# A change to a kernel

A Trainium2 kernel in raw Bass. Each change is traced through the code before it is run; then its result is given, and at the end why.

## The inputs

From the reference program:

~~~python
kernel_name = 'mk_prb_d2_jaxref_r8_0c3c84'
~~~

The reference program's inputs, by name, type and shape:

~~~text
L0_attn_x: float32 [8, 512, 128]
L0_attn_Q: float32 [64, 128, 16]
L0_attn_K: float32 [64, 128, 16]
L0_attn_V: float32 [64, 128, 16]
L0_attn_W: float32 [128, 64, 16]
L0_ffn_router_weight: float32 [32, 128]
L0_ffn_e_score_bias: float32 [32]
L0_ffn_gate_up_proj: float32 [32, 128, 128]
L0_ffn_down_proj: float32 [32, 128, 64]
L0_ffn_shared_gate_w: float32 [128, 128]
L0_ffn_shared_up_w: float32 [128, 128]
L0_ffn_shared_down_w: float32 [128, 128]
L1_attn_norm_w: float32 [128]
L1_attn_Wq: float32 [128, 128]
L1_attn_Wk: float32 [128, 64]
L1_attn_Wv: float32 [128, 64]
L1_attn_Wo: float32 [128, 128]
L1_attn_gate: float32 []
L1_attn_log_temperature: float32 []
L1_ffn_qweights: int32 [6, 128, 128]
L1_ffn_scales: float32 [6, 128, 8]
L1_ffn_biases: float32 [6, 128]
L1_ffn_lora_a: float32 [6, 32, 128]
L1_ffn_lora_b: float32 [6, 128, 32]
L1_ffn_ln_gamma: float32 [3, 128]
L1_ffn_ln_beta: float32 [3, 128]
~~~

## The kernel

This version passes the check below. Parts that the changes do not touch are left out, as marked.

~~~python
from contextlib import ExitStack
import concourse.bass as bass
from concourse import mybir
F32 = mybir.dt.float32
F32R = mybir.dt.float32r
BF16 = mybir.dt.bfloat16
I32 = mybir.dt.int32
U32 = mybir.dt.uint32
ACT = mybir.ActivationFunctionType
ALU = mybir.AluOpType
AX = mybir.AxisListType.X
P = 128
B, T, D = 8, 512, 128
TILES = T // P
H0, DQ = 16, 64
PAIRS = H0 // 2
E, I, TOPK = 32, 64, 6
UNITS = 1 + E // 2
H1, KV1, HD1 = 4, 2, 32
# ... lines 20 to 31 left out
G = 4
ROUNDS0 = B * PAIRS
# ... lines 34 to 37 left out
NCH = len(CHUNKS)
SCORE_BANK = [0, 2, 4]
SCORE_COL = {3: 0, 2: 0, 0: 384, 1: 0}
TURNS = 5
VHALVES = H0 * DQ // 512
FILLS = TILES * VHALVES
RROWS = 3
# ... lines 45 to 61 left out
def build(nc, a, out_dram):
    with ExitStack() as ctx:
# ... lines 64 to 67 left out
        x_all = sb("x_all", [P, B, TILES, D])
# ... lines 69 to 74 left out
        pt1 = sb("pt1", [P, 2, TILES, TILES, P])
# ... lines 76 to 88 left out
        wo1 = sb("wo1", [P, D])
# ... lines 90 to 97 left out
        ident = sb("ident", [P, P])
# ... lines 99 to 118 left out
        rrow = sb("rrow", [P, RROWS, T])
        pt = sb("pt", [P, 2, TILES, TILES, P])
# ... lines 121 to 133 left out
        spread = crow[:, 0, :].rearrange("p (t d) -> p t d", d=D)
# ... lines 135 to 139 left out
        ss1 = sb("ss1", [P, G, TILES * (H1 + KV1)])
        rn1 = sb("rn1", [P, G, TILES * (H1 + KV1)])
        with ExitStack() as first:
            gu_hi = first.enter_context(nc.sbuf_tensor("gu_hi", [P, UNITS, 2 * P], F32R))
            with ExitStack() as raw:
                gu_raw = raw.enter_context(nc.sbuf_tensor("gu_raw", [P, UNITS, 2 * P], F32))
            gu_lo = first.enter_context(nc.sbuf_tensor("gu_lo", [P, UNITS, 2 * P], F32R))
# ... lines 147 to 150 left out
        flat_pt = pt[:, :, :, :, :].rearrange("p h j t q -> p (h j t q)")
        flat_yt = yt[:, :, :].rearrange("p n t -> p (n t)")
        flat_crow = crow[:, :, :].rearrange("p n t -> p (n t)")
        flat_rrow = rrow[:, :, :].rearrange("p n t -> p (n t)")
# ... lines 155 to 163 left out
        xn1 = [rows(room[g][:, 0:T]) for g in range(G)]
        ht = [room[g][:, T:2 * T] for g in range(G)]
        gt = [room[g][:, 2 * T:3 * T] for g in range(G)]
        zn = [rows(room[g][:, 3 * T:4 * T]) for g in range(G)]
        qkv1 = [rows(room[g][:, 4 * T:6 * T]) for g in range(G)]
        kn1 = [rows(room[g][:, 6 * T:7 * T]) for g in range(G)]
        y1t = [room[g][:, 7 * T:8 * T] for g in range(G)]
        QK = (H1 + KV1) * HD1
        sq1 = [rows(room[g][:, 6 * T:6 * T + TILES * QK]) for g in range(G)]
        psum = ctx.enter_context(nc.psum_tensor("psum", [P, 8, 512], F32))
        bank = [psum[:, i, :] for i in range(8)]
        TURN_BANK0 = [7, 2, 3, 5, 4]
        TURN_BANK0_FIRST = [6, 2, 3, 5, 4]
# ... lines 177 to 182 stand in the diff
        SUMS = bank[5]
        ACC = bank[7]
        def rows_bank(b):
            return bank[7]
        WEIGHTS_BANK = bank[6]
        UNIT_BANKS = [bank[0:2], bank[2:4]]
        def qk_banks(n):
            if n < ROUNDS0 and n % PAIRS < 3:
                return [(bank[4], bank[5]), (bank[6], bank[5]), (bank[7], bank[6])][n % PAIRS]
            if n >= ROUNDS0 and (n - ROUNDS0) % G == 1:
                return bank[4], bank[5]
            return bank[6], bank[7]
        def logits_bank(b):
# ... lines 196 to 203 stand in the diff
        wqkv_loaded = [sem(f"wqkv_loaded{i}") for i in range(3)]
        router_loaded = sem("router_loaded")
        gu_loaded = sem("gu_loaded")
        lora_loaded = sem("lora_loaded")
        w1_loaded = sem("w1_loaded")
        w1_taken = sem("w1_taken")
        w_loaded = sem("w_loaded")
        ident_ready = sem("ident_ready")
# ... lines 212 to 253 left out
        exp1_done = [[sem(f"exp1_done{c}{h}") for h in range(2)] for c in range(NCH)]
        turned1 = [sem(f"turned1_{s}") for s in range(TURNS)]
        pt1_ready = [sem(f"pt1_ready{s}") for s in range(TURNS)]
        spread_ready = sem("spread_ready")
        sums_turned = sem("sums_turned")
        rrow_ready = sem("rrow_ready")
# ... lines 260 to 263 left out
        y_divided = sem("y_divided")
        y_done = sem("y_done")
        y_ready = sem("y_ready")
# ... lines 267 to 280 left out
        rows_done = sem("rows_done")
        rows_ready = sem("rows_ready")
# ... lines 283 to 319 left out
        GROUPS = B // G
# ... lines 321 to 347 left out
        def _(sp):
            def load_x(b):
                sp.dma_start(x_all[:, b, :, :], x_v[b, :, :, :]).then_inc(x_loaded[b], 16)
# ... lines 351 to 376 left out
            def spread_sums0(b, p):
                n = b * PAIRS + p
                if n >= RROWS:
                    sp.wait_ge(y_divided, n - RROWS + 1)
                for h in range(2):
                    sp.dma_start(rrow[h * DQ:(h + 1) * DQ, n % RROWS, :], sums[b, p, h, :].partition_broadcast(DQ)).then_inc(rrow0_loaded[n % RROWS], 16)
            for b in range(B):
# ... lines 384 to 389 left out
                for u in range(2, UNITS):
# ... lines 391 to 394 left out
                    if b == 0:
                        sp.wait_ge(y_done, PAIRS)
                        if u == 2:
                            for dst, src in lora_loads:
                                sp.dma_start(dst, src).then_inc(lora_loaded, 16)
                if b == 0:
                    sp.wait_ge(hm_ready, UNITS - 1)
                    sp.wait_ge(y_divided, PAIRS)
                    for dst, src in w1_loads:
                        sp.dma_start(dst, src).then_inc(w1_loaded, 16)
                    sp.wait_ge(lin_ready, 1)
            for b in range(B - 1):
# ... lines 407 to 413 stand in the diff
        @block.gpsimd
        def _(pool):
            setup = Chain(pool, pool_setup, 0)
            pool.memset(mhalf[:, :], -0.5).then_inc(pool_setup, 1)
            setup.n += 1
            setup.step(pool.memset(ident[:, :], 0.0))
            pool.affine_select(out=ident[:, :], in_=ident[:, :], compare_op=ALU.not_equal, fill=1.0, base=0,
                               pattern=[[-1, P]], channel_multiplier=1).then_inc(ident_ready, 1)
            def inv_sqrt0(b):
                s = slice(b * TILES, (b + 1) * TILES)
                pool.wait_ge(var_ready, b + 2)
                pool.tensor_tensor(rstd[:, s], var[:, s], mhalf[:, s], ALU.pow).then_inc(rstd_ready, 1)
            def causal_pieces(later, hide, k):
                for h in range(P // k):
                    rows_h = slice(h * k, (h + 1) * k)
# ... lines 429 to 434 left out
            for half in range(2):
                s = slice(half * TILES // 2, (half + 1) * TILES // 2)
                pool.wait_ge(var_ready, half + 1)
# ... lines 438 to 440 left out
            def spread_sums1(n):
                pool.wait_ge(rinv_ready, ROUNDS0 + 2 * n + 2)
                if n:
                    pool.wait_ge(sums_turned, n)
                heads = rinv1[:, :].rearrange("p (h t) -> p t h", h=H1)
                pool.tensor_copy(spread[:, :, :].rearrange("p t (h m) -> p t h m", h=H1),
                                 heads.unsqueeze(3).to_broadcast([P, TILES, H1, HD1])).then_inc(spread_ready, 1)
            def divide_pair(b, p):
                n = b * PAIRS + p
                pool.wait_ge(rrow0_loaded[n % RROWS], 32 * (n // RROWS + 1))
                pool.wait_ge(y_ready, n + 1)
                pool.tensor_tensor(yt[:, p, :], yt[:, p, :], rrow[:, n % RROWS, :], ALU.mult).then_inc(y_divided, 1)
# ... lines 453 to 480 left out
            def second_layer_weights():
# ... lines 482 to 487 left out
                pool.tensor_tensor(lin[:, :, :], lin[:, :, :], wf, ALU.add).then_inc(lin_ready, 1)
# ... lines 489 to 510 left out
            for q in range(GROUPS):
                n0 = q * G
                def inv_sqrt(k, g):
# ... lines 514 to 516 left out
                    pool.tensor_tensor(nmr[:, s], nmean[:, s], rstd[:, s], ALU.mult).then_inc(nmr_ready, 1)
                def add_rows1(g):
                    pool.wait_ge(tr1_done[g], q + 1)
                    pool.tensor_tensor(xn1[g], xn1[g], x_all[:, n0 + g, :, :], ALU.add).then_inc(xr_ready[g], 1)
                def inv_norms(g, half):
                    c = slice(half * TILES // 2 * (H1 + KV1), (half + 1) * TILES // 2 * (H1 + KV1))
                    pool.wait_ge(ss1_ready, n0 + g + 1)
                    pool.tensor_tensor(rn1[:, g, c], ss1[:, g, c], mhalf[:, 0:TILES // 2 * (H1 + KV1)], ALU.pow).then_inc(rn1_ready, 1)
# ... lines 525 to 572 left out
                for g in range(G):
# ... lines 574 to 576 left out
                    if g < G - 1:
                        pool.wait_ge(rrow_ready, n0 + g + 1)
                        pool.wait_ge(y_ready, copied1(n0 + g + 1))
                        pool.tensor_tensor(y1t[g], y1t[g], rrow[:, 0, :], ALU.mult).then_inc(y_divided, 1)
        @block.scalar
        def _(act):
# ... lines 583 to 586 left out
            def high_wqkv(i):
                ab, pairs = WQKV_PIECES[i]
                act.wait_ge(wqkv_loaded[i], 16)
                act.activation(wqkv_hi[:, ab, pairs, :], wqkv_raw[:, ab, pairs, :], ACT.Copy).then_inc(wqkv_hi_ready, 1)
            high_wqkv(0)
            for half in range(2):
                c = slice(half * T // 2, (half + 1) * T // 2)
                act.wait_ge(tr_done, half + 1)
                act.activation(xt_hi[:, 0, c], bank[4 + half][:, 0:T // 2], ACT.Copy).then_inc(xt_hi_ready, 1)
            act.wait_ge(router_loaded, 32)
            act.activation(rw_hi, rw_raw, ACT.Copy).then_inc(rw_hi_ready, 1)
            high_wqkv(1)
            def split_gu(k):
                u = GU_PIECES[k]
                act.wait_ge(gu_loaded, 16)
                act.activation(gu_hi[:, u, :], gu_raw[:, u, :], ACT.Copy).then_inc(gu_hi_ready, 1)
            def second_layer_weights():
                act.wait_ge(w_loaded, W_LOADS)
                act.activation(wqkv1[:, :], wqkv1[:, :], ACT.Copy, scale=norm_w[:, 0:1])
                act.activation(wo1[:, :], wo1[:, :], ACT.Copy, scale=gate1[:, 0:1]).then_inc(act_setup, 1)
                act.wait_ge(lora_done, 1)
                act.activation(lora[:, 0:512], bank[4], ACT.Copy).then_inc(lora_taken, 1)
                act.activation(lora[:, 512:NLIN * D], bank[5][:, 0:NLIN * D - 512], ACT.Copy).then_inc(lora_taken, 1)
# ... lines 610 to 612 left out
            def copy_xt(b):
                act.wait_ge(tr_done, b + 2)
                act.activation(xt_hi[:, b % 2, :], bank[4], ACT.Copy).then_inc(xt_hi_ready, 1)
# ... lines 616 to 631 left out
            def take_values(b, fills):
                for f in fills:
                    t, half = f // VHALVES, f % VHALVES
                    act.wait_ge(v_done, b * FILLS + f + 1)
                    act.activation(v_all[:, t, half * 512:(half + 1) * 512], bank[4 + f % 2], ACT.Copy).then_inc(v_taken, 1)
            def round_q(n, scale):
                act.wait_ge(qk_done, n * 2 + 1)
                act.activation(qk_hi[:, n % 2, 0, :], qk_banks(n)[0], ACT.Copy, scale=scale).then_inc(qk_hi_ready, 1)
            def round_k(n):
                act.wait_ge(qk_done, n * 2 + 2)
                act.activation(qk_hi[:, n % 2, 1, :], qk_banks(n)[1], ACT.Copy).then_inc(qk_hi_ready, 1)
            def take_tile1(rnd):
                act.wait_ge(turned, turn_count(rnd, 4))
                act.activation(pt[:, :, 0:2, 1, :], turn_bank(rnd, 4).rearrange("p (h j q) -> p h j q", h=2, q=P), ACT.Copy).then_inc(pt4_ready, 1)
            def exps1(k, c, h):
# ... lines 647 to 649 left out
                if c == 0 and k >= 2:
                    act.wait_ge(rinv_ready, ROUNDS0 + k - 1)
# ... lines 652 to 655 left out
                last.then_inc(exp1_done[c][h], 1)
            def take_tile1_1(k):
                act.wait_ge(turned1[4], k + 1)
                act.activation(turned_rows1(k)[:, :, 0:2, 1, :], turn_bank1(k, 4).rearrange("p (h j q) -> p h j q", h=2, q=P), ACT.Copy).then_inc(pt1_ready[4], 1)
            def take_sums1(n):
                act.wait_ge(sums_turned, n + 1)
                act.wait_ge(y_divided, ROUNDS0 + n)
                act.activation(rrow[:, 0, :], SUMS, ACT.Copy).then_inc(rrow_ready, 1)
            def take_sums0(b):
                act.wait_ge(rinv0_turned, b + 1)
                act.activation(rinv0_rows, SUMS[0:PAIRS * 2 * TILES, 0:P], ACT.Copy).then_inc(rinv0_copied, 1)
            def copy_y(n):
                act.wait_ge(y_done, n + 1)
                act.activation(yt[:, n % PAIRS, :], bank[6], ACT.Copy).then_inc(y_ready, 1)
            def high_part(n, u):
# ... lines 671 to 676 left out
                act.activation(hm_hi[u % 3], sg[u % 3], ACT.Copy).then_inc(hi_ready, 1)
            def copy_acc(b):
                act.wait_ge(acc_done, b + 1)
                act.activation(acc_cols, ACC, ACT.Copy).then_inc(acc_copied, 1)
# ... lines 681 to 685 left out
            def copy_combt(b):
                act.wait_ge(combt_done, b + 1)
                act.activation(combt, WEIGHTS_BANK[:, 0:P], ACT.Copy).then_inc(combt_ready, 1)
            def first_layer(b):
# ... lines 690 to 693 left out
                for p in range(PAIRS):
# ... lines 695 to 716 left out
                    if b == 0 and p >= PAIRS - len(DOWN_PIECES):
                        u = DOWN_PIECES[p - PAIRS + len(DOWN_PIECES)]
                        act.wait_ge(w_loaded, W_LOADS)
                        act.activation(down_hi[:, u, :], down_raw[:, u, :], ACT.Copy).then_inc(down_hi_ready, 1)
                    if b == 0 and p < len(GU_PIECES):
                        split_gu(p)
                    if b == 0 and p == len(GU_PIECES):
                        act.wait_ge(w_loaded, W_LOADS)
                        act.activation(w_out0[:, :, :], w_out0[:, :, :], ACT.Copy, scale=OUT0).then_inc(act_setup, 1)
                for u in range(UNITS):
# ... lines 727 to 729 left out
                    if b == B - 1:
                        if u in ROWS1_AFTER:
                            act.wait_ge(y_done, ROUNDS0)
# ... lines 733 to 749 left out
            def take_ht(q, g, first=0):
                act.wait_ge(tr1_done[g], q + 1)
                act.activation(ht[g], bank[first + g], ACT.Copy).then_inc(ht_ready[g], 1)
            def norm_rows1(n0, g):
                act.wait_ge(x1_rstd_ready, n0 + g + 1)
                for t in range(TILES):
                    k = (n0 + g) * TILES + t
                    last = act.activation(xn1[g][:, t, :], x_all[:, n0 + g, t, :], ACT.Identity, scale=rstd[:, k:k + 1], bias=nmr[:, k:k + 1])
                last.then_inc(row1_ready[g], 1)
# ... lines 759 to 765 left out
            for q in range(GROUPS):
# ... lines 767 to 826 left out
                def copy_y1(g):
                    act.wait_ge(y_done, ROUNDS0 + n0 + g + 1)
                    act.activation(y1t[g], bank[6], ACT.Copy).then_inc(y_ready, 1)
                exps1(2 * n0, 0, 0)
                exps1(2 * n0, 0, 1)
                round_q(ROUNDS0 + n0 + 1, 1.0)
                round_k(ROUNDS0 + n0 + 1)
                for g in range(G):
                    ka = 2 * (n0 + g)
                    kb = ka + 1
                    if g:
                        take_tile1_1(ka - 1)
                        if g + 1 < G:
                            round_k(ROUNDS0 + n0 + g + 1)
# ... lines 841 to 844 left out
                    exps1(kb, 0, 1)
                    exps1(kb, 0, 0)
# ... lines 847 to 850 left out
                    exps1(kb, 1, 0)
                    exps1(kb, 1, 1)
                    exps1(kb, 2, 0)
                    exps1(kb, 2, 1)
                    if g + 1 < G:
                        exps1(kb + 1, 0, 0)
                        exps1(kb + 1, 0, 1)
                    if g + 2 < G:
                        round_q(ROUNDS0 + n0 + g + 2, 1.0)
                take_tile1_1(2 * (n0 + G) - 1)
# ... lines 861 to 866 stand in the diff
        @block.vector
        def _(dve):
            chain = Chain(dve, dve_chain, 0)
            def stats0(b):
                dve.wait_ge(x_loaded[b], 16)
                for t in range(TILES):
                    last = dve.bn_stats(stats[:, b * TILES + t, :], x_all[:, b, t, :])
                chain.step(last)
            def variances0(b):
                s = slice(b * TILES, (b + 1) * TILES)
# ... lines 877 to 879 left out
                dve.tensor_scalar(var[:, s], mv[:, s, 1], EPS, None, ALU.add).then_inc(var_ready, 1)
            def norm_tile(b, t, dst):
                return dve.tensor_scalar(dst[:, t, :], x_all[:, b, t, :], mv_b[:, b, t, 0:1], rstd_b[:, b, t:t + 1], ALU.subtract, ALU.mult)
# ... lines 883 to 903 left out
            def take_logits(b):
# ... lines 905 to 909 left out
                dve.tensor_tensor(rl[:, :, :], rl[:, :, :], lg[:, :, 0, :], ALU.add).then_inc(logits_taken, 1)
                dve.wait_ge(logits_taken, b + 1)
                chain.step(dve.tensor_reduce(sm, rl[:, :, :], AX, ALU.max, negate=True))
                dve.tensor_tensor(rl[:, :, :], rl[:, :, :], over_experts(sm), ALU.add).then_inc(rl_ready, 1)
# ... lines 914 to 936 left out
            def route_divide():
                chain.step(dve.reciprocal(ri, sm))
                dve.tensor_tensor(comb_et, comb[:, :, :], over_experts(ri), ALU.mult).then_inc(comb_ready, 1)
# ... lines 940 to 954 left out
            def rest_q(n, scale):
                dve.wait_ge(qk_hi_ready, n * 2 + 1)
                dve.scalar_tensor_tensor(qk_lo[:, n % 2, 0, :], qk_banks(n)[0], scale, qk_hi[:, n % 2, 0, :].bitcast(F32),
                                         ALU.mult, ALU.subtract).then_inc(qk_lo_ready, 1)
# ... lines 959 to 961 left out
            def take_turned(rnd, steps):
                for s in steps:
                    dve.wait_ge(turned, turn_count(rnd, s))
                    dve.tensor_copy(pt[:, s % 2, :, 3 - s // 2, :], turn_bank(rnd, s).rearrange("p (j q) -> p j q", q=P)).then_inc(pt_ready, 1)
# ... lines 966 to 976 left out
            def take_turned1(k, steps):
                for s in steps:
                    dve.wait_ge(turned1[s], k + 1)
                    dve.tensor_copy(turned_rows1(k)[:, s % 2, :, 3 - s // 2, :], turn_bank1(k, s).rearrange("p (j q) -> p j q", q=P)).then_inc(pt1_ready[s], 1)
# ... lines 981 to 986 left out
            def invert_sums1(k):
                if k % 2 == 0 and k:
                    dve.wait_ge(spread_ready, k // 2)
                for c in range(NCH):
                    for h in range(2):
                        dve.wait_ge(exp1_done[c][h], k + 1)
                dve.reciprocal(rinv1[:, k % 2 * 2 * TILES:(k % 2 + 1) * 2 * TILES], rsum[:, k % 2, :]).then_inc(rinv_ready, 1)
            def first_variances(half):
# ... lines 995 to 998 left out
                dve.tensor_scalar(var[:, s], mv[:, s, 1], EPS, None, ALU.add).then_inc(var_ready, 1)
# ... lines 1000 to 1004 left out
            for half in range(2):
                c = slice(half * T // 2, (half + 1) * T // 2)
                dve.wait_ge(xt_hi_ready, half + 1)
                dve.tensor_tensor(xt_lo[:, 0, c], bank[4 + half][:, 0:T // 2], xt_hi[:, 0, c].bitcast(F32), ALU.subtract).then_inc(xt_lo_ready, 1)
# ... lines 1009 to 1015 left out
            def gate(n, u):
                dve.wait_ge(silu_done, n + 1)
                dve.tensor_tensor(sg[u % 3], sg[u % 3], UNIT_BANKS[u % 2][1], ALU.mult).then_inc(su_done, 1)
# ... lines 1019 to 1021 left out
            def hidden(b, u):
# ... lines 1023 to 1025 left out
                dve.tensor_tensor(sg[u % 3], sg[u % 3], crow[:, m % CROWS, :], ALU.mult).then_inc(hm_ready, 1)
            def add_rows(b):
                dve.wait_ge(acc_turned, b + 1)
                x = x_all[:, b, :, :].rearrange("p t d -> p (t d)")
                dve.tensor_tensor(x, x, rows_bank(b), ALU.add).then_inc(x1_ready, 1)
# ... lines 1031 to 1074 left out
            def row_stats(b, src, out_sem):
# ... lines 1076 to 1083 left out
                dve.tensor_scalar(var[:, s], mv[:, s, 1], EPS, None, ALU.add).then_inc(out_sem, 1)
            def norm_rows1(n0, g):
                dve.wait_ge(x1_rstd_ready, n0 + g + 1)
                for t in range(TILES):
                    k = (n0 + g) * TILES + t
                    last = dve.tensor_scalar(xn1[g][:, t, :], x_all[:, n0 + g, t, :], mv[:, k, 0:1], rstd[:, k:k + 1], ALU.subtract, ALU.mult)
                last.then_inc(row1_ready[g], 1)
# ... lines 1091 to 1098 left out
            for q in range(GROUPS):
# ... lines 1100 to 1105 left out
                def add_hidden(k, g):
                    dve.wait_ge(f_done, (q * (BLOCKS - 1) + k) * G + g + 1)
                    dve.scalar_tensor_tensor(ht[g], bank[g], bias_col[:, 2 * k + 1:2 * k + 2], ht[g], ALU.add, ALU.add).then_inc(h_ready, 1)
                def take_ffn(g):
# ... lines 1110 to 1112 left out
                    dve.tensor_tensor(x, x, bank[g], ALU.add).then_inc(ffn_ready, 1)
# ... lines 1114 to 1134 left out
                rest_k(ROUNDS0 + n0)
# ... lines 1136 to 1145 left out
                rest_q(ROUNDS0 + n0 + 1, 1.0)
                rest_k(ROUNDS0 + n0 + 1)
                def add_attention(g, n0=n0):
                    dve.wait_ge(rows_done, n0 + g + 1)
                    dve.tensor_tensor(x_all[:, n0 + g, :, :].rearrange("p t d -> p (t d)"), rows1_bank(g), xn1[g].rearrange("p t d -> p (t d)"),
                                      ALU.add).then_inc(rows_ready, 1)
                for g in range(G):
                    ka = 2 * (n0 + g)
                    kb = ka + 1
                    if g:
                        take_turned1(ka - 1, [2])
                        if g + 1 < G:
                            rest_q(ROUNDS0 + n0 + g + 1, 1.0)
                        row_maxima1(ka, 1)
                    row_maxima1(ka, 2)
                    if g == 0:
                        take_turned1(ka, [1, 0])
                    elif g + 1 < G:
                        rest_k(ROUNDS0 + n0 + g + 1)
                    row_maxima1(kb, 0)
                    if g:
                        take_turned1(ka, [1, 0])
                    take_turned1(ka, [2, 3] if g else [3, 2])
                    invert_sums1(ka)
# ... lines 1170 to 1175 stand in the diff
                        dve.wait_ge(rows_ready, n0 + 1)
                        norm_rows1(n0 + G, 0)
                    if g:
                        add_attention(g - 1)
                    elif q == 0:
                        add_rows(B - 1)
                    take_turned1(kb, [1])
                    invert_sums1(kb)
                    take_turned1(kb, [3])
                    if q == 0 and 0 < g < G - 1:
# ... lines 1186 to 1206 stand in the diff
                    stats1(q + 1, 0, 0)
                dve.wait_ge(y_done, ROUNDS0 + n0 + G)
                dve.wait_ge(rrow_ready, n0 + G)
                dve.tensor_tensor(y1t[G - 1], bank[6], rrow[:, 0, :], ALU.mult).then_inc(y_divided, 1)
                if q + 1 < GROUPS:
                    stats1(q + 1, 0, 1)
                add_attention(G - 1)
                if q + 1 < GROUPS:
                    dve.wait_ge(rows_ready, n0 + G)
                    norm_rows1(n0 + G, G - 1)
                    stats1(q + 1, 0, 2)
        @block.tensor
        def _(pe):
            mm = nc.tensor.matmul
            K = dict(skip_group_check=True)
            def transpose_rows(dst, src):
                for t in range(TILES):
                    last = nc.tensor.transpose(dst[:, t * P:(t + 1) * P], src[:, t, :], ident[:, :])
                return last
            pe.wait_ge(ident_ready, 1)
            def keep_at_work(times):
                for _ in range(times):
                    mm(bank[0][:, 0:P], ident[:, :], ident[:, :], start=True, stop=True)
            keep_at_work(WARM)
            def add_lora():
                pe.wait_ge(lora_loaded, 16 * len(lora_loads))
                o = psum[:, 4:6, :].rearrange("p b n -> p (b n)")
                for i in range(NLIN):
                    last = mm(o[:, i * D:(i + 1) * D], la[:, i, :], lb[:, i, :], start=True, stop=True)
# ... lines 1236 to 1241 left out
            def project_values(b, fills):
                for f in fills:
                    t, half = f // VHALVES, f % VHALVES
# ... lines 1245 to 1254 left out
            def score_products(rnd, c, masked=False):
                hi, lo = qk_hi[:, rnd % 2, :, :], qk_lo[:, rnd % 2, :, :]
# ... lines 1257 to 1274 left out
            def product1(k, c, t, part):
                hi, lo = qk_hi[:, k // 2 % 2, :, :], qk_lo[:, k // 2 % 2, :, :]
# ... lines 1277 to 1297 left out
            def turn1(k, s):
                blocks(turn_bank1(k, s), s).then_inc(turned1[s], 1)
# ... lines 1300 to 1309 left out
            def turn_sums1(n):
                pe.wait_ge(spread_ready, n + 1)
                transpose_rows(SUMS, spread).then_inc(sums_turned, 1)
            def turn_sums0(b):
                pe.wait_ge(rinv_ready, (b + 1) * PAIRS)
                pe.wait_ge(pt_ready, (b + 1) * PAIRS * (TURNS - 1))
                nc.tensor.transpose(SUMS[0:PAIRS * 2 * TILES, 0:P], rinv0[:, :], ident[:, :]).then_inc(rinv0_turned, 1)
            def weigh_values(Y, heads, m):
                for k in range(TILES):
                    first = max(k, 1)
# ... lines 1320 to 1326 left out
                last.then_inc(y_done, 1)
            def weigh_pair(n):
                p = n % PAIRS
                pe.wait_ge(pt4_ready, n + 1)
                pe.wait_ge(pt_ready, (n + 1) * (TURNS - 1))
# ... lines 1332 to 1341 left out
            def unit_down(b, u):
# ... lines 1343 to 1349 left out
                split_matmul(nc, ACC, (down_hi[:, u, :], down_lo[:, u, :]), (hm_hi[u % 3], hm_lo[u % 3]), u == 0, False, **K).then_inc(down_done, 1)
            def project_out(b, i):
                pe.wait_ge(y_divided, b * PAIRS + 2 * i + 2)
# ... lines 1353 to 1360 left out
            def turn_rows(q, g, first=0):
                pe.wait_ge(row1_ready[g], q + 1)
                transpose_rows(bank[first + g], xn1[g]).then_inc(tr1_done[g], 1)
# ... lines 1364 to 1385 left out
            def turn_weights(b):
                pe.wait_ge(comb_ready, b + 1)
                nc.tensor.transpose(WEIGHTS_BANK[:, 0:P], rexp[:, :, :].rearrange("p t e -> p (t e)"), ident[:, :]).then_inc(combt_done, 1)
# ... lines 1389 to 1391 left out
            def score_group(n):
                p = n % PAIRS
                if p:
                    pe.wait_ge(pt_ready, (n - 1) * (TURNS - 1) + 3)
# ... lines 1396 to 1408 left out
                if p:
                    pe.wait_ge(pt_ready, n * (TURNS - 1))
# ... lines 1411 to 1415 left out
            def slot(n):
# ... lines 1417 to 1434 left out
                if p < PAIRS - 2:
                    if p:
                        pe.wait_ge(y_ready, n)
# ... lines 1438 to 1440 left out
                    pe.wait_ge(pt_ready, n * (TURNS - 1) + 1)
                    project_qk(n + 2, [1])
                else:
                    pe.wait_ge(y_ready, n)
                    turn_weights(b)
                    if b:
                        pe.wait_ge(pt_ready, n * (TURNS - 1) + 1)
# ... lines 1448 to 1469 left out
            def units(b):
# ... lines 1471 to 1477 left out
                pe.wait_ge(pt_ready, n * (TURNS - 1) + 3)
                project_unit(b, 1)
                pe.wait_ge(y_ready, n)
                weigh_pair(n)
                turn_sums0(b)
                for u in range(2, UNITS):
                    project_unit(b, u)
                    if b < B - 1:
# ... lines 1486 to 1489 left out
                        if u == QK_AFTER:
                            pe.wait_ge(y_ready, n + 1)
# ... lines 1492 to 1498 left out
                    elif u in TURN1_AFTER:
# ... lines 1500 to 1502 left out
                        if g == 2:
                            pe.wait_ge(y_ready, ROUNDS0)
# ... lines 1505 to 1525 left out
            def lin_in(q, k, g):
                if k:
                    pe.wait_ge(h_ready, (q * (BLOCKS - 1) + k - 1) * G + g + 1)
                else:
                    pe.wait_ge(ht_ready[g], q + 1)
                mm(bank[g], bias_on[0:96, :], bias_bf[0:96, 2 * k, :].unsqueeze(1).to_broadcast([96, TILES, D]), start=True, stop=False, **K)
                for t in range(TILES):
                    last = mm(bank[g][:, t * P:(t + 1) * P], ht[g][:, t * P:(t + 1) * P], lin[:, 2 * k, :], start=False, stop=True, **K)
                last.then_inc(lin_done, 1)
# ... lines 1535 to 1539 left out
            lin_in(0, 0, 0)
            unit_down(B - 1, UNITS - 2)
            lin_in(0, 0, 1)
            project_out(B - 1, 1)
            lin_in(0, 0, 2)
            unit_down(B - 1, UNITS - 1)
            project_out(B - 1, 2)
            for q in range(GROUPS):
                n0 = q * G
                def turn_q(g):
                    pe.wait_ge(qkn_ready, n0 + g + 1)
                    transpose_rows(qk_banks(ROUNDS0 + n0 + g)[0], qkv1[g][:, :, 0:H1 * HD1]).then_inc(qk_done, 1)
                def turn_k(g):
                    transpose_rows(qk_banks(ROUNDS0 + n0 + g)[1], kn1[g]).then_inc(qk_done, 1)
                def weigh_batch(g):
                    v1 = (H1 + KV1) * HD1
                    for s in range(TURNS):
# ... lines 1557 to 1579 stand in the diff
                        pe.wait_ge(qkv1_ready, n0 + g)
                    elif q == 0:
                        pe.wait_ge(acc_copied, B)
                    else:
                        pe.wait_ge(y_divided, ROUNDS0 + n0)
                        pe.wait_ge(rows_ready, n0 - 1)
                    o = psum[:, 6:8, :].rearrange("p b n -> p (b n)")
                    for t in range(TILES):
                        last = mm(o[:, t * QKV1:(t + 1) * QKV1], ht[g][:, t * P:(t + 1) * P], wqkv1[:, :], start=True, stop=True)
                    last.then_inc(qkv1_done, 1)
                def turn_norm(k, g):
# ... lines 1591 to 1594 left out
                    elif q and g:
                        pe.wait_ge(rrow_ready, n0)
                    for t in range(TILES):
                        pe.wait_ge(zn_ready, ((q * BLOCKS + k) * G + g) * TILES + t + 1)
                        last = nc.tensor.transpose(bank[4 + g % 2][:, t * P:(t + 1) * P], zn[g][:, t, :], ident[:, :])
                    last.then_inc(znt_done, 1)
                def lin_out(k, g):
                    pe.wait_ge(gt_ready, (q * BLOCKS + k) * G + g + 1)
                    if k < BLOCKS - 1:
                        mm(bank[g], lin[:, 2 * k + 1, :], gt[g], start=True, stop=True).then_inc(f_done, 1)
                        return
                    mm(bank[g], bias_on[0:96, :], bias_bf[0:96, NLIN - 1, :].unsqueeze(1).to_broadcast([96, TILES, D]), start=True, stop=False, **K)
                    for t in range(TILES):
                        c = slice(t * P, (t + 1) * P)
                        mm(bank[g][:, c], ht[g][:, c], ident[:, :], is_transpose=True, start=False, stop=False, **K)
                        last = mm(bank[g][:, c], gt[g][:, c], lin[:, NLIN - 1, :], start=False, stop=True, **K)
                    last.then_inc(ffn_done, 1)
                turn_norm(0, 0)
                if q == 0:
# ... lines 1614 to 1619 left out
                    lin_in(q, 0, 3)
                else:
# ... lines 1622 to 1624 left out
                    turn_rows(q, 3)
                project_qkv(1)
                if q:
                    lin_in(q, 0, 3)
                    turn_norm(0, 2)
                lin_out(0, 1)
                lin_in(q, 1, 0)
# ... lines 1632 to 1634 left out
                lin_in(q, 1, 1)
# ... lines 1636 to 1638 left out
                lin_in(q, 1, 2)
                lin_out(1, 0)
                lin_in(q, 1, 3)
# ... lines 1642 to 1644 left out
                lin_in(q, 2, 0)
                lin_out(1, 1)
                turn_norm(1, 2)
                turn_k(0)
                lin_in(q, 2, 1)
                turn_norm(1, 3)
                lin_out(1, 2)
                lin_out(1, 3)
                def output_rows(g, n0=n0):
                    pe.wait_ge(rrow_ready, n0 + g + 1)
                    pe.wait_ge(y_divided, ROUNDS0 + n0 + g + 1)
                    for t in range(TILES):
# ... lines 1657 to 1669 stand in the diff
                turn_norm(2, 1)
                pe.wait_ge(qk_lo_ready, (ROUNDS0 + n0) * 2 + 2)
                tile_products1(2 * n0, 0, 3)
                masks1(2 * n0, 0).then_inc(scored1[0], 1)
                lin_out(2, 0)
                lin_out(2, 1)
                turn_norm(2, 2)
                turn_norm(2, 3)
# ... lines 1678 to 1686 left out
                for h in range(2):
                    pe.wait_ge(exp1_done[0][h], 2 * n0 + 1)
                tile_products1(2 * n0, 2, 1)
                masks1(2 * n0, 2).then_inc(scored1[2], 1)
                def first_pair(k):
                    for g in range(2, G):
                        pe.wait_ge(ffn_ready, n0 + g + 1)
                    turn1(k, 1)
                    turn1(k, 0)
                    pe.wait_ge(qk_lo_ready, (ROUNDS0 + n0 + 1) * 2 + 2)
                    tile_products1(k + 1, 0, 3)
                    masks1(k + 1, 0).then_inc(scored1[0], 1)
                    pe.wait_ge(exp1_done[1][1], k + 1)
                    turn1(k, 3)
                    pe.wait_ge(exp1_done[1][0], k + 1)
                    turn1(k, 2)
                    for h in range(2):
                        pe.wait_ge(exp1_done[2][h], k + 1)
                    turn1(k, 4)
                def even_pair(k, g):
                    pe.wait_ge(pt1_ready[1], k)
                    pe.wait_ge(pt1_ready[3], k)
                    masks1(k, 1, True)
                    for h in range(2):
                        pe.wait_ge(exp1_done[0][h], k + 1)
                    products_beside(k).then_inc(scored1[1], 1)
                    pe.wait_ge(pt1_ready[2], k)
                    pe.wait_ge(pt1_ready[4], k)
# ... lines 1715 to 1717 left out
                    if g + 1 < G:
                        pe.wait_ge(qk_lo_ready, (ROUNDS0 + n0 + g + 1) * 2 + 1)
                    weigh_batch(g - 1)
                    pe.wait_ge(exp1_done[1][1], k + 1)
                    turn1(k, 1)
                    if g + 1 < G:
                        pe.wait_ge(qk_lo_ready, (ROUNDS0 + n0 + g + 1) * 2 + 2)
                    else:
                        pe.wait_ge(rows_ready, n0 + g - 1)
                    turn1(k, 3)
                    pe.wait_ge(exp1_done[1][0], k + 1)
                    turn1(k, 0)
                    for h in range(2):
                        pe.wait_ge(exp1_done[2][h], k + 1)
                    turn1(k, 2)
                    turn_sums1(n0 + g - 1)
                def odd_pair(k, g):
                    pe.wait_ge(pt1_ready[0], k)
                    pe.wait_ge(pt1_ready[1], k)
                    masks1(k, 1, True)
                    if g + 1 < G:
                        pe.wait_ge(qk_lo_ready, (ROUNDS0 + n0 + g + 1) * 2 + 2)
                        if g:
                            for h in range(2):
                                pe.wait_ge(exp1_done[0][h], k + 1)
                        else:
                            pe.wait_ge(pt1_ready[2], k)
                            pe.wait_ge(pt1_ready[3], k)
# ... lines 1746 to 1749 left out
                    if g:
                        pe.wait_ge(pt1_ready[2], k)
                        pe.wait_ge(rrow_ready, n0 + g)
                    else:
                        for h in range(2):
                            pe.wait_ge(exp1_done[0][h], k + 1)
                    tile_products1(k, 2, 1)
                    masks1(k, 2).then_inc(scored1[2], 1)
                    if g + 1 < G:
                        masks1(k + 1, 0).then_inc(scored1[0], 1)
                    if g:
                        pe.wait_ge(pt1_ready[3], k)
                        turn1(k - 1, 4)
                        pe.wait_ge(y_ready, copied1(n0 + g - 1))
# ... lines 1764 to 1769 stand in the diff
                    elif q == 0:
                        pe.wait_ge(pt1_ready[4], k)
                        turn_acc(B - 1)
                    pe.wait_ge(exp1_done[1][0], k + 1)
                    turn1(k, 1)
                    if g + 2 < G:
                        pe.wait_ge(pt1_ready[0], k + 1)
                        turn_q(g + 2)
                    pe.wait_ge(exp1_done[1][1], k + 1)
                    turn1(k, 3)
                    if g + 2 < G:
                        if g:
                            pe.wait_ge(rows_ready, n0 + g)
                        elif q == 0:
                            pe.wait_ge(x1_ready, B)
                        else:
                            pe.wait_ge(pt1_ready[4], k)
                        turn_k(g + 2)
                    for h in range(2):
                        pe.wait_ge(exp1_done[2][h], k + 1)
                    turn1(k, 4)
                    turn1(k, 2)
                for g in range(G):
                    k = 2 * (n0 + g)
                    if g:
                        even_pair(k, g)
                    else:
                        first_pair(k)
# ... lines 1798 to 1816 stand in the diff
    from concourse import mybir as _mybir
    from concourse.bass_utils import run_bass_kernel_spmd as _run
    g = {k: _np.asarray(v) for k, v in inputs.items()}
    def heads_first(w):
        return w.transpose(1, 2, 0).reshape(D, H0 * DQ)
    gu = g["L0_ffn_gate_up_proj"].reshape(E // 2, 2, 2, I, D)
    gu = gu.transpose(4, 0, 2, 1, 3).reshape(D, E // 2, 2 * P)
    shared = _np.concatenate([g["L0_ffn_shared_gate_w"], g["L0_ffn_shared_up_w"]], 0).T.reshape(D, 1, 2 * P)
    dn = g["L0_ffn_down_proj"].transpose(0, 2, 1).reshape(E // 2, P, D).transpose(1, 0, 2)
    shared_dn = g["L0_ffn_shared_down_w"].T.reshape(P, 1, D)
    lay = {
# ... lines 1828 to 1830 left out
        "router": g["L0_ffn_router_weight"].T,
# ... lines 1832 to 1836 left out
        "wo1": g["L1_attn_Wo"],
# ... lines 1838 to 1843 left out
        "bias_col": g["L1_ffn_biases"].T,
        "bias_row": g["L1_ffn_biases"],
        "ln_g": g["L1_ffn_ln_gamma"].T,
        "ln_b": g["L1_ffn_ln_beta"].T,
# ... lines 1848 to 1858 left out
~~~

## The check

Each version is built for the chip and then run in the instruction-level simulator with its race detector on. The run must end, and the outputs must be finite and agree with the reference within bounds. A version can fail by a data race, a semaphore race, a deadlock, NaN or inf, wrong values, a read of memory that it has not written, or a refusal by the build. The simulator fills memory that was never written with NaN and refuses most reads of bytes that still belong to an earlier tile. The race detector takes semaphore waits and drains, with what follows from them, as order. Queue order serves between TensorE's matmuls and transposes, except in the row-tile case below; on another engine it does not order a compute instruction's write after an earlier compute instruction's read, whatever the distance. It also counts as data races, when nothing orders them, two engines on one PSUM bank and 32-partition quadrant, reads included; two matmuls from different row tiles of one tiling mode into one bank and quadrant; and two Pool instructions in which different Q7 cores both read or both write the same 16 partitions, the cores being counted from each operand's start partition. A wait on an engine's compute instruction covers its earlier compute instructions. Most reads of SBUF or PSUM bytes last written under another tensor's name are refused, padding included.

## Change 1, to the kernel above

~~~diff
--- before.py
+++ after.py
@@ -177,6 +177,8 @@
         def turn_bank(n, s):
             return bank[(TURN_BANK0 if n % PAIRS else TURN_BANK0_FIRST)[s]]
         def turn_bank1(k, s):
+            if k == 2 * B - 1:
+                return bank[[6, 0, 1, 2, 3][s]]
             if k % 2:
                 return bank[[6, 2, 4, 3, 5][s]]
             return bank[([2, 3, 4, 7, 7] if k % (2 * G) else [2, 3, 0, 1, 7])[s]]
@@ -196,8 +198,10 @@
             return bank[5] if b else bank[7]
         def rows1_bank(g):
             return bank[3] if g == G - 1 else bank[7]
-        def last_banks(half):
-            return (bank[0], bank[2]) if half else (bank[6], bank[3])
+        LAST_Y_BANKS = [bank[6], bank[0]]
+        LAST_ROWS_BANKS = [bank[1], bank[4]]
+        LAST_SUMS_BANKS = [bank[5], bank[2]]
+        LAST_TILES = [(2, 4), (0, 2)]
         def copied1(n):
             return ROUNDS0 + n - n // G
         x_loaded = [sem(f"x_loaded{i}") for i in range(B)]
@@ -407,7 +411,7 @@
                 sp.wait_ge(rows_ready, b + 1)
                 sp.dma_start(out_v[b, :, :, :], x_all[:, b, :, :]).then_inc(stored, 16)
             for half in range(2):
-                t = slice(half * TILES // 2, (half + 1) * TILES // 2)
+                t = slice(*LAST_TILES[half])
                 sp.wait_ge(rows_ready, B + half)
                 sp.dma_start(out_v[B - 1, :, t, :], x_all[:, B - 1, t, :]).then_inc(stored, 16)
             sp.wait_ge(stored, 16 * (B + 1))
@@ -861,6 +865,14 @@
                 if q + 1 < GROUPS:
                     load_table(ACT.Gelu)
                     take_ht(q + 1, 0)
+                if q + 1 == GROUPS:
+                    first, second = (slice(lo * P, hi * P) for lo, hi in LAST_TILES)
+                    act.wait_ge(y_done, ROUNDS0 + B)
+                    act.activation(y1t[G - 1][:, first], LAST_Y_BANKS[0][:, first], ACT.Copy).then_inc(y_ready, 1)
+                    act.wait_ge(sums_turned, B)
+                    act.wait_ge(y_divided, ROUNDS0 + B - 1)
+                    act.activation(rrow[:, 0, second], LAST_SUMS_BANKS[1][:, second], ACT.Copy).then_inc(rrow_ready, 1)
+                    break
                 take_sums1(n0 + G - 1)
                 if q + 1 < GROUPS:
                     take_ht(q + 1, 1)
@@ -1170,6 +1182,11 @@
                     row_maxima1(kb, 1)
                     row_maxima1(kb, 2)
                     take_turned1(kb, [0])
+                    if kb == 2 * B - 1:
+                        take_turned1(kb, [1, 2, 3])
+                        invert_sums1(kb)
+                        add_attention(g - 1)
+                        break
                     if g + 1 < G:
                         row_maxima1(kb + 1, 0)
                     elif q + 1 < GROUPS:
@@ -1186,21 +1203,23 @@
                         b = B - 3 + g
                         dve.wait_ge(x1_ready, b + 1)
                         row_stats(b, x_all[:, b, :, :], x1_var_ready)
+                if q + 1 == GROUPS:
+                    x, past = (v.rearrange("p t d -> p (t d)") for v in (x_all[:, B - 1, :, :], xn1[G - 1]))
+                    cols = [slice(lo * P, hi * P) for lo, hi in LAST_TILES]
+                    y = y1t[G - 1]
+                    dve.wait_ge(sums_turned, B)
+                    dve.wait_ge(y_ready, copied1(B) + 1)
+                    dve.tensor_tensor(y[:, cols[0]], y[:, cols[0]], LAST_SUMS_BANKS[0][:, cols[0]], ALU.mult).then_inc(y_divided, 1)
+                    dve.wait_ge(y_done, ROUNDS0 + B + 1)
+                    dve.wait_ge(rrow_ready, B)
+                    dve.tensor_tensor(y[:, cols[1]], LAST_Y_BANKS[1][:, cols[1]], rrow[:, 0, cols[1]], ALU.mult).then_inc(y_divided, 1)
+                    for half, c in enumerate(cols):
+                        dve.wait_ge(rows_done, n0 + G + half)
+                        dve.tensor_tensor(x[:, c], LAST_ROWS_BANKS[half][:, c], past[:, c], ALU.add).then_inc(rows_ready, 1)
+                    break
                 take_turned1(2 * (n0 + G) - 1, [2])
-                if q + 1 < GROUPS:
-                    dve.wait_ge(rows_ready, n0 + 2)
-                    norm_rows1(n0 + G, 1)
-                if q + 1 == GROUPS:
-                    dve.wait_ge(rrow_ready, n0 + G)
-                    halves = [slice(h * T // 2, (h + 1) * T // 2) for h in range(2)]
-                    for h, c in enumerate(halves):
-                        dve.wait_ge(y_done, ROUNDS0 + n0 + G + h)
-                        dve.tensor_tensor(y1t[G - 1][:, c], last_banks(h)[0][:, c], rrow[:, 0, c], ALU.mult).then_inc(y_divided, 1)
-                    x, past = (v.rearrange("p t d -> p (t d)") for v in (x_all[:, B - 1, :, :], xn1[G - 1]))
-                    for h, c in enumerate(halves):
-                        dve.wait_ge(rows_done, n0 + G + h)
-                        dve.tensor_tensor(x[:, c], last_banks(h)[1][:, c], past[:, c], ALU.add).then_inc(rows_ready, 1)
-                    break
+                dve.wait_ge(rows_ready, n0 + 2)
+                norm_rows1(n0 + G, 1)
                 if q + 1 < GROUPS:
                     dve.wait_ge(rows_ready, n0 + G - 1)
                     norm_rows1(n0 + G, G - 2)
@@ -1557,23 +1576,15 @@
                         pe.wait_ge(pt1_ready[s], 2 * (n0 + g) + 2)
                     weigh_values(bank[6],
                                  [((pt, pt1)[j][:, h, :, :, :], lambda k, c=v1 + j * HD1: qkv1[g][:, k, c:c + HD1]) for j in range(2) for h in range(2)], HD1)
-                def weigh_last(g):
+                def weigh_tile(half, t, keys):
                     v1 = (H1 + KV1) * HD1
-                    for s in range(TURNS):
-                        pe.wait_ge(pt1_ready[s], 2 * (n0 + g) + 2)
-                    heads = [((pt, pt1)[j][:, h, :, :, :], v1 + j * HD1) for j in range(2) for h in range(2)]
-                    for half in range(2):
-                        Y = last_banks(half)[0]
-                        for k in range(2 * half + 2):
-                            lo, hi = max(k, 1, 2 * half), 2 * half + 2
-                            for i, (rows_t, c) in enumerate(heads):
-                                last = mm(Y[i * HD1:(i + 1) * HD1, lo * P:hi * P], qkv1[g][:, k, c:c + HD1], rows_t[:, k, lo:hi, :].rearrange("p t q -> p (t q)"),
-                                          start=(k == 0), stop=(k == 2 * half + 1), tile_position=(0, i * HD1), **K)
-                        if half == 0:
-                            for i, (rows_t, c) in enumerate(heads):
-                                last = mm(Y[i * HD1:(i + 1) * HD1, 0:P], qkv1[g][:, 0, c:c + HD1], rows_t[:, 3, 2, :], start=False, stop=True,
-                                          tile_position=(0, i * HD1), **K)
-                        last.then_inc(y_done, 1)
+                    for k in keys:
+                        for i in range(H1):
+                            c = v1 + i // 2 * HD1
+                            rows_t = (pt, pt1)[i // 2][:, i % 2, :, :, :]
+                            last = mm(LAST_Y_BANKS[half][i * HD1:(i + 1) * HD1, t * P:(t + 1) * P], qkv1[G - 1][:, k, c:c + HD1],
+                                      rows_t[:, k, t, :] if t else rows_t[:, 3, 2, :], start=(k == 0), stop=(k == t), tile_position=(0, i * HD1), **K)
+                    return last
                 def project_qkv(g):
                     pe.wait_ge(ht_ready[g], q + 1)
                     if g:
@@ -1657,13 +1668,41 @@
                         c = slice(t * P, (t + 1) * P)
                         last = mm(rows1_bank(g)[:, c], y1t[g][:, c], wo1[:, :], start=True, stop=True)
                     last.then_inc(rows_done, 1)
-                def last_rows(g):
-                    for half in range(2):
-                        pe.wait_ge(y_divided, ROUNDS0 + n0 + g + 1 + half)
-                        for t in range(2 * half, 2 * half + 2):
-                            c = slice(t * P, (t + 1) * P)
-                            last = mm(last_banks(half)[1][:, c], y1t[g][:, c], wo1[:, :], start=True, stop=True)
-                        last.then_inc(rows_done, 1)
+                def last_rows(half):
+                    pe.wait_ge(y_divided, ROUNDS0 + B + half)
+                    lo, hi = LAST_TILES[half]
+                    for t in range(lo, hi):
+                        c = slice(t * P, (t + 1) * P)
+                        last = mm(LAST_ROWS_BANKS[half][:, c], y1t[G - 1][:, c], wo1[:, :], start=True, stop=True)
+                    last.then_inc(rows_done, 1)
+                def finish(k):
+                    turn1(k, 1)
+                    pe.wait_ge(pt1_ready[4], k)
+                    output_rows(G - 2)
+                    pe.wait_ge(exp1_done[1][0], k + 1)
+                    turn1(k, 2)
+                    pe.wait_ge(pt1_ready[0], k + 1)
+                    pe.wait_ge(pt1_ready[1], k + 1)
+                    weigh_tile(0, 3, range(0, 2))
+                    pe.wait_ge(exp1_done[1][1], k + 1)
+                    turn1(k, 3)
+                    weigh_tile(0, 3, range(2, 4))
+                    for h in range(2):
+                        pe.wait_ge(exp1_done[2][h], k + 1)
+                    turn1(k, 4)
+                    pe.wait_ge(pt1_ready[2], k + 1)
+                    pe.wait_ge(pt1_ready[3], k + 1)
+                    weigh_tile(0, 2, range(3)).then_inc(y_done, 1)
+                    weigh_tile(1, 0, range(1))
+                    pe.wait_ge(spread_ready, B)
+                    for half, (lo, hi) in enumerate(LAST_TILES):
+                        for t in range(lo, hi):
+                            last = nc.tensor.transpose(LAST_SUMS_BANKS[half][:, t * P:(t + 1) * P], spread[:, t, :], ident[:, :])
+                    last.then_inc(sums_turned, 1)
+                    pe.wait_ge(pt1_ready[4], k + 1)
+                    weigh_tile(1, 1, range(2)).then_inc(y_done, 1)
+                    last_rows(0)
+                    last_rows(1)
                 lin_in(q, 2, 2)
                 lin_in(q, 2, 3)
                 turn_norm(2, 0)
@@ -1764,6 +1803,9 @@
                     for h in range(2):
                         pe.wait_ge(exp1_done[0][h], k + 1)
                     turn1(k, 0)
+                    if k == 2 * B - 1:
+                        finish(k)
+                        return
                     if g:
                         pe.wait_ge(pt1_ready[4], k)
                         output_rows(g - 1)
@@ -1798,19 +1840,17 @@
                     odd_pair(k + 1, g)
                 if q + 1 < GROUPS:
                     turn_rows(q + 1, 0)
+                if q + 1 == GROUPS:
+                    break
                 pe.wait_ge(pt1_ready[4], 2 * (n0 + G))
                 turn_sums1(n0 + G - 1)
-                if q + 1 < GROUPS:
-                    turn_rows(q + 1, 1)
-                    lin_in(q + 1, 0, 0)
-                    weigh_batch(G - 1)
-                    turn_rows(q + 1, 2)
-                    lin_in(q + 1, 0, 1)
-                    output_rows(G - 1)
-                    lin_in(q + 1, 0, 2)
-                else:
-                    weigh_last(G - 1)
-                    last_rows(G - 1)
+                turn_rows(q + 1, 1)
+                lin_in(q + 1, 0, 0)
+                weigh_batch(G - 1)
+                turn_rows(q + 1, 2)
+                lin_in(q + 1, 0, 1)
+                output_rows(G - 1)
+                lin_in(q + 1, 0, 2)
 def kernel(**inputs):
     import numpy as _np
     import concourse.bacc as _bacc
~~~

### Trace

1. Hunks in order.
- `turn_bank1`: k = 15 now maps s 0..4 to banks 6, 0, 1, 2, 3.
- `last_banks` gives way to Y banks 6/0, row banks 1/4, sum banks 5/2, with `LAST_TILES` (2,4) then (0,2).
- SP stores tiles 2:4 first, then 0:2.
- ACT: in the last group it copies half of Y from bank 6 and half of the sums from bank 2, then breaks.
- DVE: for kb = 15 it takes steps 1, 2, 3, inverts the sums, adds attention and breaks; then a new tail.
- PE: `weigh_last` becomes `weigh_tile`, `last_rows` takes a half, `finish` is new, `odd_pair` returns early, and the final loop breaks.

2. Which exponentials feed which turn? `take_turned1` stores step s at head s%2, row tile 3 - s//2. So s = 0,1 are tile 3, and s = 2,3 are tile 2 plus tile 0 in slot 3. Step 4 is tile 1. `first_pair` pairs turn 3 with `exp1_done[1][1]`, turn 2 with `[1][0]` and turn 4 with `[2]`. `finish(15)` runs turn 1 after both `exp1_done[0][h]` >= 16, turn 2 after `[1][0]`, turn 3 after `[1][1]` and turn 4 after both `[2][h]`. Each turn has its source.

3. Are the new turn banks free? SCORE_BANK puts chunk 0 from bank 0, chunk 1 from bank 2 and chunk 2 from bank 4, two banks each.
- Turns 1 and 2 go to banks 0 and 1, after both heads of chunk 0.
- Turn 3 goes to bank 2, after both heads of chunk 1; turn 4 goes to bank 3, likewise.
- No k = 16 scores follow to claim bank 0.
- How `exps1` waits on the maxima is left out, but its printed counts are unchanged and DVE issues `row_maxima1(15, 1)` and `(15, 2)` before taking any turn of 15.
- Turn 0 keeps bank 6 and its old waits.

4. `output_rows(2)` writes bank 7, last used by turns 3 and 4 of k = 14. The wait `pt1_ready[3]` >= 15 stands in `odd_pair` and `pt1_ready[4]` >= 15 in `finish`. It needs `rrow_ready` >= 7, already waited in `odd_pair`, and `y_divided` >= 71, batch 6 by Pool. Pool needs `y_ready` >= copied1(7) = 70 from ACT. ACT's place for `copy_y1(2)` is in left-out lines, but the old path needed the same event at nearly the same point, before turn 1 of 15. DVE is then waiting on turn 1, which PE has already issued; no cycle appears.

5. Could DVE and PE block each other? DVE takes 0, 1, 2, 3. PE issues 0, 1, rows(2), 2, then waits takes 0 and 1. Turn 3 waits only on ACT, whose exponentials of chunk 1 need maxima already issued. PE waits takes 2 and 3 after turn 4. `invert_sums1(15)` needs the three chunks' exponentials; k is odd, so no spread wait. Then `add_attention(2)` waits `rows_done` >= 7, which `output_rows(2)` gave. Pool's `spread_sums1(7)` needs `rinv_ready` 80 and `sums_turned` 7, giving `spread_ready` 8 = B. Closed without a loop.

6. Accumulation in bank 6. Tile 3: k = 0 with start, k = 1, then turn 3 in bank 2, then k = 2 and 3 with stop. Only afterwards does tile 2 start with k = 0. By the Trainium skill's PSUM page, the first matmul of a group clears bits over the whole bank in that quadrant, but no data. Tile 3 is complete by then, so nothing is lost. In bank 0, tile 0 is a single product, complete before tile 1 starts. All use row tile 0 with column positions 0, 32, 64, 96, so no two row tiles meet.

7. Operands of `weigh_tile`: i//2 selects pt or pt1 and the value column, i%2 the head, the same order as the removed heads list. Tile 0 reads `rows_t[:, 3, 2, :]`, where steps 2 and 3 put it. Keys: tile 3 has 0..3, tile 2 has 0..2, tile 1 has 0..1, tile 0 has 0. The waits on `pt1_ready[0..3]` >= 16 precede their reads and `[4]` >= 16 precedes tile 1. The pt side needs counts of 15, passed earlier.

8. Bank reuse at the end.
- Bank 6: turn 0 taken.
- Bank 0: turn 1 taken, by `pt1_ready[1]` >= 16.
- Bank 5: chunk 2 exponentials done and SUMS of batch 6 copied, by `rrow_ready` >= 7.
- Bank 2: turn 3 taken.
- Bank 1: turn 2 taken.
- Bank 4: chunk 2 done.

No reader of these remains when PE writes.

9. Counts. `y_done` is 71 after batch 6, then 72 and 73. ACT waits 72 and makes `y_ready` 70 + 1 = 71; DVE waits copied1(8)+1 = 64+8-2+1 = 71. `sums_turned` reaches 8 once, after the transposes into both banks. ACT makes `rrow_ready` 8. DVE makes `y_divided` 72 then 73; `last_rows` waits 72 and 73. `rows_done` goes 8, 9 and `rows_ready` 8, 9; SP waits 8 and 9.

10. Could ACT's `y_divided` >= 71 be met by DVE's increment instead of Pool's? DVE's first follows `sums_turned` 8, which PE issues after its own wait for 71. Pool's increment is therefore ordered first.

11. Data hazards in the tail. ACT writes y1t[3] columns 256:512. The room overlap with `sq1[3]` is 6T + 4·192 = 6T + 768, ending exactly at 7T + 256, so ACT's half lies beyond it. The q = 0 readers of y1t[3] are PE matmuls earlier than `y_done` 72. DVE multiplies that half by bank 5 columns 256:512, ordered by `y_ready` and `sums_turned`. ACT overwrites rrow columns 0:256 after `y_divided` 71, Pool's last read. DVE's other half reads bank 0 and rrow after 73 and 8. Each DVE instruction has one PSUM input, as the PSUM page requires.

12. Do two engines meet in one bank? ACT reads 6 and 2, DVE reads 5, 0, 1, 4, and PE's late writes are tile 1 into 0 before 73, then 1 and 4 before `rows_done`. ACT's read of bank 3 (`take_tile1_1(15)`) meets no one, since PE leaves bank 3 alone afterwards.

13. Output columns: half 0 is tiles 2, 3 in `x[:, c]`, in `LAST_ROWS_BANKS[0]` and in SP's slice alike. The breaks leave no later instruction on any queue that q = 0 needs; q = 0's sequences keep their order and still include `take_sums1` and `weigh_batch(3)`.

14. Weighing: no fault was found. The riskiest new access is turn 1 of k = 15 into bank 0, followed by the weighted values of tile 0 there; `exp1_done[0][h]` >= 16 and `pt1_ready[1]` >= 16 close it. The residual risk lies in left-out ACT and Pool lines. The forecast is a pass.

Verdict before the run: it passes the check (chance of passing: 88 in 100).

### Result

The version passed the check. It also gave the right result on a Trainium2 chip.

## Why change 1 passed

A near version failed with a data race:

~~~text
PsumBankConflict: PSUM bank conflict (core 0): DVE READ(psum) and the earlier Activation READ(psum) both use PSUM bank 5, partitions 0-31, and nothing orders them: the earlier instruction is Activation instruction #1523 and engine DVE is only synchronized with Activation instructions through #1522.
Prior Instruction I-4633 : ACT Activation wait:S[y_divided]>=71 out=[dt.float32@rrow_set:[[1536, 128], [1, 256]]] in=[dt.float32@psum_set+2560:[[4096, 128], [1, 256]], 0, 1, 0] func=ActivationFunctionType.Copy  update:S[rrow_ready]++1
[cut]
~~~

From that version to this one:

~~~diff
--- before.py
+++ after.py
@@ -201,4 +201,5 @@
         LAST_Y_BANKS = [bank[6], bank[0]]
         LAST_ROWS_BANKS = [bank[1], bank[4]]
+        LAST_SUMS_BANKS = [bank[5], bank[2]]
         LAST_TILES = [(2, 4), (0, 2)]
         def copied1(n):
@@ -871,5 +872,5 @@
                     act.wait_ge(sums_turned, B)
                     act.wait_ge(y_divided, ROUNDS0 + B - 1)
-                    act.activation(rrow[:, 0, second], SUMS[:, second], ACT.Copy).then_inc(rrow_ready, 1)
+                    act.activation(rrow[:, 0, second], LAST_SUMS_BANKS[1][:, second], ACT.Copy).then_inc(rrow_ready, 1)
                     break
                 take_sums1(n0 + G - 1)
@@ -1209,5 +1210,5 @@
                     dve.wait_ge(sums_turned, B)
                     dve.wait_ge(y_ready, copied1(B) + 1)
-                    dve.tensor_tensor(y[:, cols[0]], y[:, cols[0]], SUMS[:, cols[0]], ALU.mult).then_inc(y_divided, 1)
+                    dve.tensor_tensor(y[:, cols[0]], y[:, cols[0]], LAST_SUMS_BANKS[0][:, cols[0]], ALU.mult).then_inc(y_divided, 1)
                     dve.wait_ge(y_done, ROUNDS0 + B + 1)
                     dve.wait_ge(rrow_ready, B)
@@ -1694,5 +1695,9 @@
                     weigh_tile(0, 2, range(3)).then_inc(y_done, 1)
                     weigh_tile(1, 0, range(1))
-                    turn_sums1(B - 1)
+                    pe.wait_ge(spread_ready, B)
+                    for half, (lo, hi) in enumerate(LAST_TILES):
+                        for t in range(lo, hi):
+                            last = nc.tensor.transpose(LAST_SUMS_BANKS[half][:, t * P:(t + 1) * P], spread[:, t, :], ident[:, :])
+                    last.then_inc(sums_turned, 1)
                     pe.wait_ge(pt1_ready[4], k + 1)
                     weigh_tile(1, 1, range(2)).then_inc(y_done, 1)
~~~

The easiest place to break is the split of the last sums between ACT and DVE. ACT copies the columns of tiles 0 and 1 into `rrow`, while DVE multiplies tiles 2 and 3 straight from PSUM. Both are released by `sums_turned` >= 8, and DVE's extra wait, `y_ready` >= 71, covers only ACT's preceding copy of Y.

In the near version both read `SUMS`, which is bank 5. The message names the Activation read at `psum_set+2560` = 5·512, updating `rrow_ready`. It says DVE is synchronized only through #1522, and the read is #1523. The DVE side is likely the multiply by `SUMS[:, cols[0]]`. Disjoint columns do not help: the check's rule and the PSUM page both count two engines on one bank and quadrant, reads included.

Here `LAST_SUMS_BANKS = [bank[5], bank[2]]` separates them, and the four transposes write two tiles to each bank before the single `sums_turned` increment.

Bank 2 is free: it last held turn 3 of k = 15, and PE waited `pt1_ready[3]` >= 16. Bank 5 is free after the chunk 2 exponentials and `rrow_ready` >= 7. DVE's later reads use banks 0, 1 and 4, none of which ACT reads at that point.

The trace in hindsight. The forecast was right. Step 12 decides it, with steps 8 and 9: ACT reads banks 6 and 2 (and 3 earlier), DVE reads 5, 0, 1 and 4. Recounted: copied1(8) + 1 = 64 + 8 - 2 + 1 = 71; `y_done` 72 and 73; `rinv_ready` 80; `sq1[3]` ends at 6T + 768 = 7T + 256. 

Steps 3 and 4 rested on left-out ACT lines (the waits in `exps1`, the place of `copy_y1(2)`), and step 7 on the unseen body of `turned_rows1`. The pass settles those for the simulator, and the chip run gave the right result. Step 14 named turn 1 and tile 0 in bank 0 as the riskiest access; the near version's failure lay at the sums bank instead.

To carry over. When a PSUM result that one engine read is split between ACT and DVE by columns, list the bank each reads and the last instruction of the other engine that its waits cover. Two unordered reads of one bank and quadrant by two engines conflict even at disjoint columns.
